# Start-up schedule of the fused attention and mixture-of-experts kernel: SBUF layout, weight splitting on Pool, and the engine order of the first two steps

A Trainium2 kernel in raw Bass, reviewed for correctness before it was run.

## The reference

~~~python
import numpy as np
import jax
import jax.numpy as jnp
def _softmax(x, axis=-1):
    return jax.nn.softmax(x, axis=axis)
def _gelu(x):
    return jax.nn.gelu(x, approximate=True)
def _silu(x):
    return jax.nn.silu(x)
def _sigmoid(x):
    return jax.nn.sigmoid(x)
def _layernorm(x, axis=-1, eps=1e-05):
    m = jnp.mean(x, axis=axis, keepdims=True)
    v = jnp.var(x, axis=axis, keepdims=True)
    return (x - m) / jnp.sqrt(v + eps)
def _scatter_add(tgt, idx, src, axis=0):
    return tgt.at[idx].add(src)
def _segment_sum(src, seg, n):
    return jax.ops.segment_sum(src, seg, n)
kernel_name = 'mk_sandwich_d1_jaxref_r4_fd27de'
def setup_inputs(seed: int=0):
    np.random.seed(seed)
    _w = jnp.asarray
    def _L0_attn_setup():
        import jax, jax.numpy as jnp
        import numpy as np
        key = jax.random.key(seed)
        k1, k2, k3 = jax.random.split(key, 3)
        B, L, D = (8, 1024, 256)
        s = 1.0 / np.sqrt(D)
        return {'x': jax.random.normal(k1, (B, L, D), dtype=jnp.float32), 'Wg': jax.random.normal(k2, (D, D), dtype=jnp.float32) * s, 'bg': jnp.zeros((D,), dtype=jnp.float32), 'Wo': jax.random.normal(k3, (D, D), dtype=jnp.float32) * s, 'bo': jnp.zeros((D,), dtype=jnp.float32)}
    _L0_attn_in = _L0_attn_setup()
    def _L0_ffn_setup():
        import jax, jax.numpy as jnp
        import numpy as np
        E = 8
        C = 320
        D = 256
        H = 1024
        B, S = (4, 512)
        key = jax.random.key(seed)
        ks = jax.random.split(key, 12)
        sc = 0.02
        return {'input': jax.random.normal(ks[0], (B, S, D), jnp.float32), 'router_w': jax.random.normal(ks[1], (D, E), jnp.float32) * sc, 'router_b': jnp.zeros((E,), jnp.float32), 'w1': jax.random.normal(ks[2], (E, D, H), jnp.float32) * sc, 'b1': jnp.zeros((E, H), jnp.float32), 'w2': jax.random.normal(ks[3], (E, H, D), jnp.float32) * sc, 'b2': jnp.zeros((E, D), jnp.float32), 'ow1': jax.random.normal(ks[4], (D, H), jnp.float32) * sc, 'ob1': jnp.zeros((H,), jnp.float32), 'ow2': jax.random.normal(ks[5], (H, D), jnp.float32) * sc, 'ob2': jnp.zeros((D,), jnp.float32)}
    _L0_ffn_in = _L0_ffn_setup()
    _d = {'L0_attn_x': _L0_attn_in['x'], 'L0_attn_Wg': _L0_attn_in['Wg'], 'L0_attn_bg': _L0_attn_in['bg'], 'L0_attn_Wo': _L0_attn_in['Wo'], 'L0_attn_bo': _L0_attn_in['bo'], 'L0_ffn_router_w': _L0_ffn_in['router_w'], 'L0_ffn_router_b': _L0_ffn_in['router_b'], 'L0_ffn_w1': _L0_ffn_in['w1'], 'L0_ffn_b1': _L0_ffn_in['b1'], 'L0_ffn_w2': _L0_ffn_in['w2'], 'L0_ffn_b2': _L0_ffn_in['b2'], 'L0_ffn_ow1': _L0_ffn_in['ow1'], 'L0_ffn_ob1': _L0_ffn_in['ob1'], 'L0_ffn_ow2': _L0_ffn_in['ow2'], 'L0_ffn_ob2': _L0_ffn_in['ob2']}
    _x0 = _d['L0_attn_x']
    _d['L0_attn_x'] = jax.random.normal(jax.random.fold_in(jax.random.key(seed), 1), (16, 1024, 256), dtype=_x0.dtype)
    del _x0
    return _d
def reference(L0_attn_x, L0_attn_Wg, L0_attn_bg, L0_attn_Wo, L0_attn_bo, L0_ffn_router_w, L0_ffn_router_b, L0_ffn_w1, L0_ffn_b1, L0_ffn_w2, L0_ffn_b2, L0_ffn_ow1, L0_ffn_ob1, L0_ffn_ow2, L0_ffn_ob2):
    def _L0_attn_ref(x, Wg, bg, Wo, bo):
        import jax, jax.numpy as jnp
        import numpy as np
        g = jax.nn.sigmoid(jnp.einsum('bld,ed->ble', x, Wg) + bg)
        a = 1.0 - g
        b = g * x
        def combine(c1, c2):
            a1, b1 = c1
            a2, b2 = c2
            return (a2 * a1, a2 * b1 + b2)
        _, h = jax.lax.associative_scan(combine, (a, b), axis=1)
        return jnp.einsum('bld,ed->ble', h, Wo) + bo
    def _L0_ffn_ref(input, router_w, router_b, w1, b1, w2, b2, ow1, ob1, ow2, ob2):
        import jax, jax.numpy as jnp
        import numpy as np
        E = 8
        C = 320
        D = 256
        H = 1024
        B, S = (4, 512)
        Bq, Sq, Dq = input.shape
        N = Bq * Sq
        xf = input.reshape(N, Dq)
        probs = jax.nn.softmax(xf @ router_w + router_b, axis=-1)
        eid = jnp.argmax(probs, axis=-1)
        onehot = jax.nn.one_hot(eid, E, dtype=xf.dtype)
        rank = (jnp.cumsum(onehot, axis=0)[jnp.arange(N), eid] - 1.0).astype(jnp.int32)
        valid = rank < C
        pos = jnp.where(valid, rank, 0)
        vmask = valid.astype(xf.dtype)[:, None]
        buf = jnp.zeros((E, C, Dq), xf.dtype).at[eid, pos].add(xf * vmask)
        h = jax.nn.relu(jnp.einsum('ecd,edh->ech', buf, w1) + b1[:, None, :])
        y = jnp.einsum('ech,ehd->ecd', h, w2) + b2[:, None, :]
        y_tok = y[eid, pos] * vmask
        yov = jax.nn.relu(xf @ ow1 + ob1) @ ow2 + ob2
        out = y_tok + yov * (1.0 - vmask)
        return out.reshape(Bq, Sq, Dq)
    x = L0_attn_x
    x = x + _layernorm(_L0_attn_ref(_layernorm(x, axis=-1), L0_attn_Wg, L0_attn_bg, L0_attn_Wo, L0_attn_bo), axis=-1)
    x = x + _layernorm(_L0_ffn_ref(_layernorm(x, axis=-1), L0_ffn_router_w, L0_ffn_router_b, L0_ffn_w1, L0_ffn_b1, L0_ffn_w2, L0_ffn_b2, L0_ffn_ow1, L0_ffn_ob1, L0_ffn_ow2, L0_ffn_ob2), axis=-1)
    return x
_drawn_inputs = setup_inputs
def setup_inputs(seed=0):
    import zlib
    import numpy as np
    out = dict(_drawn_inputs(seed))
    spreads = {'L0_attn_bg': (0.0, 0.1),
     'L0_attn_bo': (0.0, 0.1),
     'L0_ffn_router_b': (0.0, 0.1),
     'L0_ffn_b1': (0.0, 0.1),
     'L0_ffn_b2': (0.0, 0.1),
     'L0_ffn_ob1': (0.0, 0.1),
     'L0_ffn_ob2': (0.0, 0.1)}
    factors = {}
    for name, (base, spread) in spreads.items():
        noise = np.random.default_rng([zlib.crc32(name.encode()), seed]).standard_normal(out[name].shape)
        drawn = base * np.exp(spread * noise) if base else spread * noise
        out[name] = jnp.asarray(drawn.astype(out[name].dtype))
    for name, factor in factors.items():
        out[name] = (out[name] * factor).astype(out[name].dtype)
    return out
~~~

## The kernel before

This version passed the check below.

Parts that the change does not touch are left out, as marked.

~~~python
from contextlib import ExitStack
import concourse.bass as bass
from concourse import mybir
ALU = mybir.AluOpType
ACT = mybir.ActivationFunctionType
F32 = mybir.dt.float32
F32R = mybir.dt.float32r
BF16 = mybir.dt.bfloat16
I32 = mybir.dt.int32
AX_X = mybir.AxisListType.X
P = 128
D = 256
DC = D // P
H = 1024
HC = H // P
E = 8
C = 320
TG = 4
GT = TG * P
ROW = D + 3
PITCH = 260
ET = -(-C // P)
QUAD = P // TG
EPS = 1e-5
NOWHERE = 1.0e6
TIE = 2.0 ** -25
# ... lines 27 to 36 left out
def sandwich_kernel(nc, x, Wg, bg, Wo, bo, router_w, router_b, w1, b1, w2, b2, ow1, ob1, ow2, ob2, out):
    B, L, _ = x.shape
    N = B * L
    NG = N // GT
    assert L == 2 * GT and Wg.shape == (D, D) and w1.shape == (E, D, H)
    out_rows = out.rearrange("b l d -> (b l) d")
    with ExitStack() as ctx:
        def sb(name, shape, dt=F32):
            return ctx.enter_context(nc.sbuf_tensor(name, shape, dt))
        def sem(name):
            return ctx.enter_context(nc.semaphore(name))
        def sems(name):
            return [sem(f"{name}{v}") for v in range(2)]
        xbuf = nc.dram_tensor("xbuf", [E * C, ROW], F32).ap()
        stage = sb("stage", [P, 2, 2048])
        WgT = [sb(f"WgT_{p}", [P, DC, D], F32R) for p in ("hi", "lo")]
        WoT = [sb(f"WoT_{p}", [P, DC, D], F32R) for p in ("hi", "lo")]
        rw = sb("rw", [P, DC, 2 * E], F32R)
        rw_raw = sb("rw_raw", [P, DC, 2 * E])
        W1 = [[sb(f"W1_{p}{v}", [P, DC, H], F32R) for p in ("hi", "lo")] for v in range(2)]
        W2 = [[sb(f"W2_{p}{v}", [P, HC, D], F32R) for p in ("hi", "lo")] for v in range(2)]
        bias_rows = sb("bias_rows", [P, P])
        biasT = sb("biasT", [P, P])
        neg_bg = sb("neg_bg", [P, DC])
        bo_b = sb("bo_b", [P, D])
        ob2_b = sb("ob2_b", [P, D])
        b2_b = sb("b2_b", [P, E, D])
        rb_b = sb("rb_b", [P, E])
        OB1 = E * HC
        BG = OB1 + HC
        ident = sb("ident", [P, P])
        upto = sb("upto", [P, P], BF16)
        ones = sb("ones", [P, P], BF16)
        first = sb("first", [P, E])
        row0 = sb("row0", [P, E])
        mhalf = sb("mhalf", [P, TG])
        zrow = sb("zrow", [P, ROW])
        warm = sb("warm", [P, 1])
        id_int = sb("id_int", [P, 2, TG], I32)
        xin = [sb(f"xin{v}", [P, TG, D]) for v in range(2)]
        xe = [xin[v][:].rearrange("p t d -> p (t d)")[:, 0:ET * PITCH].rearrange("p (t d) -> p t d", d=PITCH)
              for v in range(2)]
        tok = sb("tok", [P, TG, D])
        ngx = sb("ngx", [P, DC, GT])
        xnT_hi = sb("xnT_hi", [P, DC, GT], F32R)
        xnT_lo = sb("xnT_lo", [P, DC, GT], F32R)
        keep = sb("keep", [P, DC, GT])
        hst = [sb(f"hst{v}", [P, DC, GT]) for v in range(2)]
        hst_hi = sb("hst_hi", [P, DC, GT], F32R)
        hst_lo = sb("hst_lo", [P, DC, GT], F32R)
        att = sb("att", [P, TG, D])
        x1 = [sb(f"x1_{v}", [P, TG, PITCH]) for v in range(2)]
        tok2 = sb("tok2", [P, TG, D])
        xfT_hi = sb("xfT_hi", [P, DC, GT], F32R)
        xfT_lo = sb("xfT_lo", [P, DC, GT], F32R)
        hid = [sb(f"hid{v}", [P, GT]) for v in range(2)]
        hid_hi = [sb(f"hid_hi{r}", [P, GT], F32R) for r in range(4)]
        hid_lo = [sb(f"hid_lo{r}", [P, GT], F32R) for r in range(4)]
        late = [W1[0][p][:].rearrange("p c h -> p (c h)") for p in range(2)]
        def hid_of(j, p, tail=False):
            if tail and j >= 4:
                return late[p][:, (j - 4) * GT:(j - 3) * GT]
            return (hid_hi, hid_lo)[p][j % 4]
        ysb = sb("ysb", [P, TG, D])
        outt = [sb(f"outt{v}", [P, TG, D]) for v in range(2)]
        def by_feature(buf):
            return buf[:].rearrange("p t d -> p (t d)").rearrange("p (c n) -> p c n", c=DC)
        W_raw = [outt[n][:, DC:2 * DC, :] for n in range(2)]
        xn_raw = [by_feature(ysb), by_feature(tok2)]
        xf_raw = by_feature(ysb)
        st = [sb(f"st{k}", [P, TG, 6]) for k in range(4)]
        mv = [sb(f"mv{k}", [P, TG, 2]) for k in range(4)]
        veps = [sb(f"veps{k}", [P, TG]) for k in range(4)]
        nmean = [sb(f"nmean{k}", [P, TG]) for k in range(4)]
        rstd = {k: sb(f"rstd{k}", [P, TG]) for k in (0, 1, 3)}
        nmr = {k: sb(f"nmr{k}", [P, TG]) for k in (0, 1, 3)}
        lgT = sb("lgT", [P, P])
        lg = [sb(f"lg{k}", [P, TG, E]) for k in range(3)]
        lmax = sb("lmax", [P, TG])
        cand = sb("cand", [P, TG, E])
        cmax = sb("cmax", [P, TG])
        oh = sb("oh", [P, TG, E], BF16)
        seen = sb("seen", [P, E], BF16)
        seen_g = sb("seen_g", [P, E])
        rk = [sb(f"rk{k}", [P, TG, E]) for k in range(4)]
        slot = sb("slot", [P, TG])
        idx = [sb(f"idx{v}", [P, TG], I32) for v in range(2)]
        oidx = [sb(f"oidx{v}", [P, ET], I32) for v in range(2)]
        psT = ctx.enter_context(nc.psum_tensor("psT", [P, DC, GT], F32))
        psA = ctx.enter_context(nc.psum_tensor("psA", [P, 2, GT], F32))
        psH = ctx.enter_context(nc.psum_tensor("psH", [P, 2, GT], F32))
        psY = ctx.enter_context(nc.psum_tensor("psY", [P, 2, GT], F32))
# ... lines 129 to 217 left out
        def _(sp):
# ... lines 219 to 236 left out
            sp.wait_ge(s_rw_z, 1)
            sp.dma_start(rw_raw[:, :, 0:E], router_w.rearrange("(c p) e -> p c e", p=P)).then_inc(s_w["rw"], 16)
            sp.wait_ge(s_w["ow2"], 16)
            sp.wait_ge(s_w["ow1"], 16)
            sp.dma_start(b2_b[:], b2.partition_broadcast(P)).then_inc(s_w["b2"], 16)
            sp.wait_ge(s_const, 1)
            sp.dma_start(xbuf.rearrange("(n p) c -> p n c", p=P),
                         zrow[:].unsqueeze(1).to_broadcast([P, E * C // P, ROW])).then_inc(s_xbuf0, 16)
            def load_w1(e):
                i, v = e
# ... lines 247 to 257 left out
            def step(i, u):
# ... lines 259 to 261 left out
                if live(far, NG):
                    sp.wait_ge(s_x1, cnt(nxt, 1, 1))
                    load(far)
            sp.wait_ge(s_x1, 1)
            load((1, 0))
            step(0, 0)
# ... lines 268 to 278 left out
            def load_rows(e):
# ... lines 280 to 283 left out
                sp.dma_start(xe[v][:, 0:C // P, 0:ROW], rows[0:full].rearrange("(t p) c -> p t c", p=P))\
                    .then_inc(s_xe[v], 16)
                sp.dma_start(xe[v][0:C - full, C // P, 0:ROW], rows[full:C]).then_inc(s_xe[v], 16)
            sp.wait_ge(s_we_hi, 4)
            sp.wait_ge(s_we_lo, 4)
# ... lines 289 to 314 left out
        def _(pool):
# ... lines 316 to 318 left out
            pool.memset(mhalf[:], -0.5)
            pool.memset(zrow[:], 0.0).then_inc(s_pc, 1)
            pool.wait_ge(s_pc, 3)
            pool.affine_select(out=ident[:], in_=ident[:], compare_op=ALU.not_equal, fill=1.0, base=0,
# ... lines 323 to 327 left out
            pool.iota(row0[:], pattern=[[C, E]], base=-1, channel_multiplier=0, allow_small_or_imprecise_dtypes=True)
            pool.iota(id_int[:], pattern=[[GT, 2], [P, TG]], base=0, channel_multiplier=1).then_inc(s_const, 1)
            pool.wait_ge(s_const, 1)
            for v in range(2):
                pool.tensor_copy(x1[v][:, :, D:D + 1], id_int[:, v, :].unsqueeze(2)).then_inc(s_id, 1)
            def deviation(k, g, n, extra=0, t0=0):
                pool.wait_ge(s_ve[k], cnt(g, 1, 1) + extra)
                pool.tensor_tensor(rstd[k][:, t0:n], veps[k][:, t0:n], mhalf[:, t0:n], ALU.pow).then_inc(s_rs[k], 1)
                pool.wait_ge(s_rs[k], cnt(g, 1, 1) + extra)
                pool.tensor_tensor(nmr[k][:, t0:n], nmean[k][:, t0:n], rstd[k][:, t0:n], ALU.mult).then_inc(s_nm[k], 1)
# ... lines 338 to 383 left out
            def state_lo(g):
                i, v = g
                pool.wait_ge(s_wo, cnt(g, 2, 0))
                for c in range(DC):
                    pool.wait_ge(s_h_hi, cnt(g, 2, c + 1))
                    pool.tensor_tensor(hst_lo[:, c, :], hst[v][:, c, :], hst_hi[:, c, :].bitcast(F32), ALU.subtract)\
                        .then_inc(s_h_lo, 1)
            def step(i, u):
                prev, now, nxt, far = grp(i, u, -1), grp(i, u, 0), grp(i, u, 1), grp(i, u, 2)
                if live(prev, NG):
                    deviation(3, prev, TG, t0=sure(prev))
                if live(far, NG):
                    norm0(far)
                if live(nxt, NG):
                    deviation(1, nxt, TG)
                    renumber(nxt)
                    norm2(nxt)
                if live(now, NG):
                    dispatch(now, range(TG))
                if live(far, NG):
                    state_lo(far)
            def overflow_lo(m, q):
                W = (W1, W2)[m]
                for half in range(2):
                    cols = slice(q * 1024 + half * 512, q * 1024 + (half + 1) * 512)
                    hi = W[1][0][:].rearrange("p a b -> p (a b)")[:, cols]
                    dst = W[1][1][:].rearrange("p a b -> p (a b)")[:, cols]
                    pool.wait_ge(s_ow_hi, 2 * m + q + 1)
                    pool.tensor_tensor(dst, stage[:, m, cols], hi.bitcast(F32), ALU.subtract).then_inc(s_ow_lo, 1)
            def first_step(now, nxt, far):
                deviation(1, nxt, TG)
                norm0(far)
                deviation2(nxt)
                dispatch(now, range(TG))
                state_lo(far)
            def second_step(prev, now, nxt, far):
                norm0(far)
                deviation(3, prev, TG, t0=sure(prev))
                deviation(1, nxt, TG)
                renumber(nxt)
                norm2(nxt)
                dispatch(now, range(TG))
                state_lo(far)
            deviation(0, (0, 0), TG)
            deviation(0, (0, 1), TG)
            overflow_lo(0, 0)
            deviation(1, (0, 0), TG)
            overflow_lo(0, 1)
            deviation2((0, 0))
            overflow_lo(1, 0)
            overflow_lo(1, 1)
            pool.wait_ge(s_xbuf0, 16)
            first_step((0, 0), (0, 1), (1, 0))
            second_step((0, 0), (0, 1), (1, 0), (1, 1))
            with pool.Fori(1, NG // 2 - 1) as i:
                for u in range(2):
                    step(i, u)
            for u in range(2):
                step(NG // 2 - 1, u)
            def keep_rows(e):
                i, v = e
                if live(grp(i, v, -2), E):
                    pool.wait_ge(s_out, cnt(grp(i, v, -2), 1, 1) + NG)
# ... lines 447 to 451 left out
                pool.sem_inc(s_held, 1)
                pool.tensor_copy(x1[v][:, 0:ET, 0:D + 1], xe[v][:, 0:ET, 0:D + 1]).then_inc(s_pre, 1)
            def rows_of(e):
                i, v = e
# ... lines 456 to 458 left out
                pool.sem_inc(s_held, 1)
                pool.tensor_copy(oidx[v][:].unsqueeze(2), x1[v][:, 0:ET, D:D + 1]).then_inc(s_oidx, 1)
            def store_tile(v, t):
                n = min(P, C - t * P)
# ... lines 463 to 472 left out
            def last_deviation(t):
                e, c = (E // 2 - 1, 1), slice(t, t + 1)
                pool.wait_ge(s_ve[3], cnt(e, 1, 1) + NG + t)
                pool.tensor_tensor(rstd[3][:, c], veps[3][:, c], mhalf[:, c], ALU.pow).then_inc(s_rs[3], 1)
            def last_store(t):
                pool.wait_ge(s_oidx, cnt((E // 2 - 1, 1), 1, 1))
# ... lines 479 to 513 left out
        def _(act):
# ... lines 515 to 523 left out
            act.wait_ge(s_wT, 3)
            act.activation(biasT[:], psH[:, 0, 0:P], ACT.Copy).then_inc(s_biasT, 1)
            def relu(g, j, n, bias, base=0, at=0, tail=False):
                act.wait_ge(s_l1, cnt(g, HC, j + 1) + base)
                act.wait_ge(s_hid_lo, cnt(g, HC, max(j - 1, 0)) + base)
                act.activation(hid[j % 2][:, at:n], psH[:, j % 2, at:n], ACT.Relu, bias=bias).then_inc(s_hid, 1)
                act.wait_ge(s_hid, cnt(g, HC, j + 1) + base)
                if not tail:
                    act.wait_ge(s_l2, cnt(g, HC, max(j - 3, 0)) + base)
                act.activation(hid_of(j, 0, tail)[:, at:n], hid[j % 2][:, at:n], ACT.Copy).then_inc(s_hid_hi, 1)
            def norm1(g):
                act.wait_ge(s_nm[1], cnt(g, 1, 1))
                act.wait_ge(s_att, cnt(g, 2, 2))
                for t in range(TG):
                    last = act.activation(att[:, t, :], att[:, t, :], ACT.Identity, bias=nmr[1][:, t:t + 1],
                                          scale=rstd[1][:, t:t + 1])
                last.then_inc(s_u, 1)
            def norm3(g, n, base=0, t0=0):
                act.wait_ge(s_nm[3], cnt(g, 1, 1) + base)
# ... lines 543 to 552 left out
            def sigmoid(g):
                act.wait_ge(s_scan, cnt(g, 2, 0))
                for c in range(DC):
                    act.wait_ge(s_gate, cnt(g, 2, c + 1))
                    act.activation(keep[:, c, :], psA[:, c, :], ACT.Sigmoid, bias=neg_bg[:, c:c + 1], scale=-1.0)\
                        .then_inc(s_keep, 1)
            def state_hi(g, cs=range(DC)):
                i, v = g
                act.wait_ge(s_wo, cnt(g, 2, 0))
                for c in cs:
                    act.wait_ge(s_scan, cnt(g, 2, c + 1))
                    act.activation(hst_hi[:, c, :], hst[v][:, c, :], ACT.Copy).then_inc(s_h_hi, 1)
            def xf_hi(g, n, base=0, turned=psT):
                act.wait_ge(s_l1, cnt(g, HC, 0) + HC * base)
                act.wait_ge(s_lgT, cnt(g, 1, 0) if not base else NG)
                for c in range(DC):
                    act.wait_ge(s_T1, cnt(g, 2, c + 1) + 2 * base)
                    act.activation(xfT_hi[:, c, 0:n], turned[:, c, 0:n], ACT.Copy).then_inc(s_xf_hi, 1)
            def logits_out(g):
                act.wait_ge(s_lgT, cnt(g, 1, 1))
# ... lines 573 to 586 left out
            def step(i, u):
                now, nxt, far = grp(i, u, 0), grp(i, u, 1), grp(i, u, 2)
                run, up, ahead = live(now, NG), live(nxt, NG), live(far, NG)
                def hidden(js):
                    if run:
                        for j in js:
# ... lines 593 to 615 left out
                if ahead:
                    state_hi(far)
            def first_step(now, nxt, far):
                def relu_whole(j):
                    act.wait_ge(s_l1, j + 1)
                    if j >= 2:
                        act.wait_ge(s_l2, j - 1)
                    at = sure(now) * P
                    act.activation(hid[j % 2][:, at:GT], psH[:, j % 2, at:GT], ACT.Relu,
                                   bias=biasT[:, OB1 + j:OB1 + j + 1]).then_inc(s_hid, 1)
                relu_whole(0)
                logits_out(now)
                relu_whole(1)
                norm1(nxt)
                for j in range(2, 7):
                    relu_whole(j)
                xn_hi(far)
                relu_whole(7)
                sigmoid(far)
                xf_hi(nxt, GT, turned=psH)
            def second_step(prev, now, nxt, far):
                def hidden(*js):
                    for j in js:
                        relu(now, j, GT, biasT[:, OB1 + j:OB1 + j + 1])
                hidden(0)
                logits_out(now)
                hidden(1)
                state_hi(nxt)
                hidden(2)
                norm3(prev, TG, t0=sure(prev))
                hidden(3, 4)
                xn_hi(far)
                norm1(nxt)
                hidden(5)
                sigmoid(far)
                hidden(6, 7)
                xf_hi(nxt, GT)
                state_hi(far)
            def overflow_hi(m, q):
                dst = (W1, W2)[m][1][0][:].rearrange("p a b -> p (a b)")
                act.wait_ge(s_w[("ow1", "ow2")[m]], 16)
                act.activation(dst[:, q * 1024:(q + 1) * 1024], stage[:, m, q * 1024:(q + 1) * 1024], ACT.Copy)\
                    .then_inc(s_ow_hi, 1)
# ... lines 659 to 673 left out
            def turned_hi(n, W):
                act.wait_ge(s_wT_raw, n + 1)
                act.activation(W[0][:], W_raw[n], ACT.Copy).then_inc(s_wT_hi, 1)
            xn_copy((0, 0), (0,))
            act.wait_ge(s_biasT, 2)
            sigmoid((0, 0))
            first_norm0((0, 1))
            overflow_hi(0, 0)
            overflow_hi(0, 1)
            xn_copy((0, 1), (0, 1))
            turned_hi(0, WgT)
            sigmoid((0, 1))
            norm1((0, 0))
            turned_hi(1, WoT)
            overflow_hi(1, 0)
            overflow_hi(1, 1)
            act.wait_ge(s_w["rw"], 16)
            act.activation(rw[:, :, 0:E], rw_raw[:, :, 0:E], ACT.Copy).then_inc(s_rw_hi, 1)
            xf_copy((0, 0))
            first_step((0, 0), (0, 1), (1, 0))
            second_step((0, 0), (0, 1), (1, 0), (1, 1))
            with act.Fori(1, NG // 2 - 1) as i:
                for u in range(2):
                    step(i, u)
            for u in range(2):
# ... lines 699 to 727 left out
        def _(dve):
            dve.memset(bias_rows[:], 0.0).then_inc(s_bias_z, 1)
            dve.memset(seen[:], 0.0).then_inc(s_seen, 1)
            dve.memset(warm[:], 0.0).then_inc(s_warm, 1)
            dve.memset(lgT[:], 0.0).then_inc(s_lgT_z, 1)
            dve.memset(rw_raw[:], 0.0).then_inc(s_rw_z, 1)
            dve.sem_inc(s_xn_lo, 2 * DC)
            dve.sem_inc(s_xf_lo, DC)
# ... lines 736 to 758 left out
            def stats0(g):
                read_rows0(g)
                moments(0, g, TG)
            def xn_lo(g):
                dve.wait_ge(s_gate, cnt(g, 2, 0))
                for c in range(DC):
                    dve.wait_ge(s_xn_hi, cnt(g, 2, c + 1))
                    dve.tensor_tensor(xnT_lo[:, c, :], psT[:, c, :], xnT_hi[:, c, :].bitcast(F32), ALU.subtract)\
                        .then_inc(s_xn_lo, 1)
            def recurrence(g, cs=range(DC)):
                i, v = g
                if live(grp(i, v, -2), NG):
                    dve.wait_ge(s_h_lo, cnt(grp(i, v, -2), 2, 2))
                for c in cs:
                    gated(g, c)
                    scanned(g, c)
            def gated(g, c):
                dve.wait_ge(s_keep, cnt(g, 2, c + 1))
                dve.scalar_tensor_tensor(out=ngx[:, c, :], in0=keep[:, c, :], scalar=-1.0, in1=psT[:, c, :],
                                         op0=ALU.add, op1=ALU.mult).then_inc(s_ngx, 1)
            def scanned(g, c):
                i, v = g
                if v == 1:
                    dve.wait_ge(s_scan, cnt(g, 2, 0))
                dve.wait_ge(s_ngx, cnt(g, 2, c + 1))
                carry = hst[0][:, c, GT - 1:GT] if v == 1 else 0.0
                dve.tensor_tensor_scan(hst[v][:, c, :], keep[:, c, :], ngx[:, c, :], carry, ALU.mult,
                                       ALU.subtract).then_inc(s_scan, 1)
            def attended(g):
                for a in range(2):
                    dve.wait_ge(s_wo, cnt(g, 2, a + 1))
                    dve.tensor_tensor(att[:, 2 * a:2 * a + 2, :], psA_t[:, 2 * a:2 * a + 2, :],
                                      bo_b[:].unsqueeze(1).to_broadcast([P, 2, D]), ALU.add).then_inc(s_att, 1)
            def stats1(g):
                dve.wait_ge(s_att, cnt(g, 2, 2))
                stats(1, lambda t: att[:, t, :], g, TG)
            def residual1(g):
                i, v = g
                if live(grp(i, v, -2), NG):
                    dve.wait_ge(s_scat[v], landed(grp(i, v, -2), TG))
                    dve.wait_ge(s_out, cnt(grp(i, v, -2), 1, 1))
                dve.wait_ge(s_u, cnt(g, 1, 1))
                dve.tensor_tensor(x1[v][:, :, 0:D], att[:], xin[v][:], ALU.add).then_inc(s_x1, 1)
            def residual2(g):
                i, v = g
                dve.wait_ge(s_z, cnt(g, 1, 1))
# ... lines 805 to 809 left out
            def read_rows2a(g):
                dve.wait_ge(s_x1, cnt(g, 1, 1))
                read_rows(2, lambda t: x1[g[1]][:, t, 0:D], TG)
            def stats2(g):
                read_rows2a(g)
                moments(2, g, TG)
            def xf_lo(g, n, base=0, turned=psT):
                for c in range(DC):
                    dve.wait_ge(s_xf_hi, cnt(g, 2, c + 1) + 2 * base)
                    dve.tensor_tensor(xfT_lo[:, c, 0:n], turned[:, c, 0:n], xfT_hi[:, c, 0:n].bitcast(F32),
                                      ALU.subtract).then_inc(s_xf_lo, 1)
            def choose(g):
                def link(n):
                    dve.wait_ge(s_rt, cnt(g, 6, n))
# ... lines 824 to 842 left out
                dve.tensor_tensor(oh[:], cand[:], cmax[:].unsqueeze(2).to_broadcast([P, TG, E]), ALU.is_equal)\
                    .then_inc(s_oh, 1)
            def place(g):
                i, v = g
                def link(n):
# ... lines 848 to 913 left out
            def last_result(e, t):
                dve.wait_ge(s_l2, cnt(e, HC, 3 + t + 1) + EL1)
                dve.tensor_tensor(ysb[:, t, :], last_sum[t], b2_b[:, e[0] * 2 + e[1], :], ALU.add).then_inc(s_y, 1)
                dve.wait_ge(s_y, cnt(e, 2, 0) + 2 * NG + t + 1)
                dve.bn_stats(st[3][:, t, :], ysb[:, t, :]).then_inc(s_st[3], 1)
                dve.wait_ge(s_st[3], cnt(e, 1, 1) + NG + t)
                dve.bn_aggr(mv[3][:, t, :], st[3][:, t, :]).then_inc(s_ag[3], 1)
                dve.wait_ge(s_ag[3], cnt(e, 1, 1) + NG + t)
                dve.tensor_scalar(veps[3][:, t:t + 1], mv[3][:, t, 1:2], EPS, None, ALU.add).then_inc(s_ve[3], 1)
                dve.tensor_scalar(ysb[:, t, :], ysb[:, t, :], mv[3][:, t, 0:1], None, ALU.subtract).then_inc(s_tail_z, 1)
            def last_out(e, t):
# ... lines 925 to 927 left out
                dve.scalar_tensor_tensor(out=outt[v][:, t, :], in0=ysb[:, t, :], scalar=rstd[3][:, t:t + 1],
                                         in1=x1[v][:, t, 0:D], op0=ALU.mult, op1=ALU.add).then_inc(s_tail_out, 1)
            def last_rows(e):
                i, v = e
# ... lines 932 to 947 left out
            def step(i, u):
                now, nxt, far = grp(i, u, 0), grp(i, u, 1), grp(i, u, 2)
                run, up, ahead = live(now, NG), live(nxt, NG), live(far, NG)
                def low(*js):
                    if run:
                        for j in js:
# ... lines 954 to 989 left out
                if live(next_x, NG):
                    read_rows0(next_x)
                low(7)
                if up:
                    xf_lo(nxt, GT)
                if live(next_x, NG):
                    moments(0, next_x, TG)
                if run and not up:
                    xf_lo((0, 0), C, NG)
                if run:
                    result(now, ob2_b[:].unsqueeze(1), TG, t0=sure(now))
                if run and up:
                    stats3(now, TG, t0=sure(now))
            def first_step(now, nxt, far, next_x):
                attended(nxt)
                dve.sem_inc(s_h_lo, DC)
                stats1(nxt)
                dve.wait_ge(s_rw_hi, 1)
                dve.tensor_tensor(rw[:, :, E:2 * E], rw_raw[:, :, 0:E], rw[:, :, 0:E].bitcast(F32), ALU.subtract)\
                    .then_inc(s_rw_lo, 1)
                turned_lo(0, WgT)
                turned_lo(1, WoT)
                stats0(far)
                residual1(nxt)
                stats2(nxt)
                choose(now)
                norm2(nxt, x1, TG)
                stats0(next_x)
                xn_lo(far)
                place(now)
                xf_lo(nxt, GT, turned=psH)
                for c in range(DC):
                    gated(far, c)
                for c in range(DC):
                    scanned(far, c)
                result(now, ob2_b[:].unsqueeze(1), TG, t0=sure(now))
            def second_step(prev, now, nxt, far, next_x):
                def low(*js):
                    for j in js:
                        lo(now, j, GT)
                low(0, 1)
                choose(now)
                low(2)
                stats3(prev, TG, t0=sure(prev))
                attended(nxt)
                low(3)
                stats1(nxt)
                residual2(prev)
                low(4)
                place(now)
                xn_lo(far)
                residual1(nxt)
                stats2(nxt)
                low(5)
                recurrence(far)
                low(6)
                read_rows0(next_x)
                low(7)
                xf_lo(nxt, GT)
                moments(0, next_x, TG)
                result(now, ob2_b[:].unsqueeze(1), TG)
                stats3(now, TG)
            def turned_lo(n, W):
                dve.wait_ge(s_wT_hi, n + 1)
                dve.tensor_tensor(W[1][:], W_raw[n], W[0][:].bitcast(F32), ALU.subtract)\
                    .then_inc(s_wT_lo, 1)
            def first_rows(k, dst, src, n=1):
                dve.wait_ge(s_nm[k], n)
                for t in range(TG):
# ... lines 1059 to 1061 left out
            stats0((0, 0))
            first_rows(0, tok, xin[0]).then_inc(s_tok, 1)
            dve.wait_ge(s_biasT, 1)
            dve.tensor_scalar(neg_bg[:], biasT[:, BG:BG + DC], -1.0, None, ALU.mult).then_inc(s_biasT, 1)
            dve.wait_ge(s_T0, DC)
            dve.tensor_copy(xn_raw[0][:, 1, :], psT[:, 1, :]).then_inc(s_xn_raw_v, 1)
            stats0((0, 1))
            recurrence((0, 0))
            dve.wait_ge(s_w["bcast"], 48)
            attended((0, 0))
            dve.sem_inc(s_h_lo, DC)
            stats1((0, 0))
            recurrence((0, 1), (0,))
            residual1((0, 0))
            stats2((0, 0))
            recurrence((0, 1), (1,))
            norm2((0, 0), x1, TG)
            dve.wait_ge(s_w["b2"], 16)
            first_step(*(grp(0, 0, k) for k in range(4)))
            second_step(*(grp(0, 0, k) for k in range(5)))
            with dve.Fori(1, NG // 2 - 2) as i:
                for u in range(2):
                    step(i, u)
            for u in range(4):
                step(*grp(NG // 2 - 2, u, 0))
            last_group = (NG // 2 - 1, 1)
            def estep(i, u):
                prev, now, nxt = grp(i, u, -1), grp(i, u, 0), grp(i, u, 1)
                for j in range(HC):
                    lo(now, j, C, EL1, tail=not live(nxt, E))
# ... lines 1092 to 1126 left out
        def _(pe):
            def keep_clock(n):
                for _ in range(n):
                    pe.matmul(psY[:, 0, :], ones[:], ones[:].unsqueeze(1).to_broadcast([P, TG, P]), start=True, stop=True)
# ... lines 1131 to 1139 left out
            pe.wait_ge(s_w["bias"], 48)
            pe.transpose(psH[:, 0, 0:P], bias_rows[:], ident[:]).then_inc(s_wT, 1)
            def split_product(dst, w, ws, r, rs, k, last_k):
                w_hi, w_lo = w[0][ws], w[1][ws]
# ... lines 1144 to 1147 left out
            ALL = slice(None)
# ... lines 1149 to 1157 left out
            def gate(g):
# ... lines 1159 to 1161 left out
                if live(prev, NG):
                    pe.wait_ge(s_att, cnt(prev, 2, 2))
                prev = grp(g[0], g[1], -2)
                if live(prev, NG):
# ... lines 1166 to 1171 left out
            def project(g, tiles=range(TG)):
                pe.wait_ge(s_keep, cnt(g, 2, 2))
                pe.wait_ge(s_h_hi, cnt(g, 2, 2))
                pe.wait_ge(s_h_lo, cnt(g, 2, 2))
                for t in tiles:
                    for k in range(DC):
# ... lines 1178 to 1181 left out
            def transposes1(g, n, base=0):
# ... lines 1183 to 1193 left out
                for c in range(DC):
                    for t in range(n):
                        last = pe.transpose(psT[:, c, t * P:(t + 1) * P], tok2[:, t, c * P:(c + 1) * P], ident[:])
                    last.then_inc(s_T1, 1)
            def first_transposes1(g, turned):
                pe.wait_ge(s_tok2, cnt(g, 1, 1))
                for c in range(DC):
# ... lines 1201 to 1209 left out
            def logits_by_token(g):
                pe.wait_ge(s_lgT_sb, cnt(g, 1, 1))
                pe.sem_inc(s_held_pe, 1)
                pe.transpose(psT[:, 1, 0:P], lgT[:], ident[:]).then_inc(s_lg, 1)
            def rank(g):
                if live(grp(g[0], g[1], 1), NG):
                    pe.wait_ge(s_att, cnt(g, 2, 4))
                pe.wait_ge(s_seen, cnt(g, 1, 1))
                pe.wait_ge(s_oh, cnt(g, 1, 1))
# ... lines 1219 to 1281 left out
            def gate_whole(g):
                if g[1]:
                    pe.wait_ge(s_att, cnt(g, 2, 0))
                for m in range(DC):
                    for k in range(DC):
# ... lines 1287 to 1294 left out
                    last.then_inc(s_gate, 1)
            def project_whole(g, k):
                i, v = g
                pe.wait_ge(s_keep, cnt(g, 2, 2))
                pe.wait_ge(s_scan, cnt(g, 2, k + 1))
                for t in range(TG):
                    last = pe.matmul(psA_t[:, t, :], hst[v][:, k, t * P:(t + 1) * P], W_raw[1][:, k, :],
# ... lines 1302 to 1304 left out
            def first_step(now, nxt, far):
                at = sure(now) * P
                def layer1_whole(j):
                    pe.wait_ge(s_hid, max(j - 1, 0))
                    for k in range(DC):
                        if j == 0:
                            pe.wait_ge(s_xf_raw, k + 1)
                        last = pe.matmul(psH[:, j % 2, at:GT], stage_w1()[:, k, j * P:(j + 1) * P], xf_raw[:, k, at:GT],
                                         start=(k == 0), stop=(k == DC - 1))
                    last.then_inc(s_l1, 1)
                def layer2_whole(j):
                    pe.wait_ge(s_hid, j + 1)
                    for t in range(sure(now), TG):
                        last = pe.matmul(psY_t[:, t, :], hid[j % 2][:, t * P:(t + 1) * P], stage_w2()[:, j, :],
                                         start=(j == 0 and t % 2 == 0), stop=(j == HC - 1), skip_group_check=True)
                    last.then_inc(s_l2, 1)
                pe.wait_ge(s_w["ow1"], 16)
                pe.wait_ge(s_biasT, 1)
                layer1_whole(0)
                pe.wait_ge(s_w["rw"], 16)
                pe.wait_ge(s_ngx, cnt(nxt, 2, 2))
                for k in range(DC):
                    last = pe.matmul(logitsT, rw_raw[:, k, :], xf_raw[:, k, :], start=(k == 0), stop=(k == DC - 1))
                last.then_inc(s_lgT, 1)
                layer1_whole(1)
                logits_by_token(now)
                pe.wait_ge(s_w["ow2"], 16)
                for j in range(2, HC):
                    layer1_whole(j)
                    if j == 5:
                        rank(now)
                    if j == 6:
                        transposes0(far)
                    layer2_whole(j - 2)
                pe.wait_ge(s_wT_lo, 2)
                gate(far)
                pe.wait_ge(s_hid, HC)
                first_transposes1(nxt, psH)
                layer2_whole(HC - 2)
                layer2_whole(HC - 1)
            def second_step(prev, now, nxt, far):
                pe.wait_ge(s_xf_hi, cnt(now, 2, 2))
                pe.wait_ge(s_xf_lo, cnt(now, 2, 2))
                pe.wait_ge(s_ow_lo, 4)
# ... lines 1349 to 1372 left out
            A, B = (0, 0), (0, 1)
            keep_clock(4)
            transposes0(A)
            keep_clock(2)
            pe.wait_ge(s_wT_raw, 2)
            gate_whole(A)
            keep_clock(3)
            project_whole(A, 0)
            project_whole(A, 1)
            pe.wait_ge(s_ngx, cnt(A, 2, 2))
            transposes0(B)
            keep_clock(2)
            gate_whole(B)
            keep_clock(4)
            project_whole(B, 0)
            keep_clock(14)
            project_whole(B, 1)
            first_transposes1(A, psY)
            first_step(A, B, (1, 0))
            second_step(A, B, (1, 0), (1, 1))
            with pe.Fori(1, NG // 2 - 1) as i:
                for u in range(2):
                    step(i, u)
            for u in range(2):
                step(NG // 2 - 1, u)
            def estep(i, u):
                now, nxt = grp(i, u, 0), grp(i, u, 1)
                pe.wait_ge(s_we_lo, cnt(now, 8, 4))
                pe.wait_ge(s_xf_hi, cnt(now, 2, 2) + 2 * NG)
# ... lines 1402 to 1435 left out
_INS = ["L0_attn_x", "L0_attn_Wg", "L0_attn_bg", "L0_attn_Wo", "L0_attn_bo", "L0_ffn_router_w", "L0_ffn_router_b",
        "L0_ffn_w1", "L0_ffn_b1", "L0_ffn_w2", "L0_ffn_b2", "L0_ffn_ow1", "L0_ffn_ob1", "L0_ffn_ow2", "L0_ffn_ob2"]
def kernel(**inputs):
# ... lines 1439 to 1443 left out
    for name in _INS:
        a = np.ascontiguousarray(inputs[name])
        arrays[name] = a
        args.append(nc.dram_tensor(name, a.shape, mybir.dt.from_np(a.dtype), kind="ExternalInput").ap())
    args.append(nc.dram_tensor("out", arrays["L0_attn_x"].shape, F32, kind="ExternalOutput").ap())
# ... lines 1449 to 1452 left out
~~~

## The change

The change shortens the hand-scheduled start of the kernel. The first group's attention normalisation moves from ScalarE to VectorE. The Pool splits of the overflow weights are spread out and each is tied to a point of VectorE or ScalarE progress. Group B's second projection moves behind the first overflow matmul, and the two opening steps are reordered so that routing, ranking and the next gates start sooner. SBUF tensors are reordered without changing their sizes.

~~~diff
--- before.py
+++ after.py
@@ -47,33 +47,24 @@
             return ctx.enter_context(nc.semaphore(name))
         def sems(name):
             return [sem(f"{name}{v}") for v in range(2)]
         xbuf = nc.dram_tensor("xbuf", [E * C, ROW], F32).ap()
+        st = [sb(f"st{k}", [P, TG, 6]) for k in range(4)]
         stage = sb("stage", [P, 2, 2048])
         WgT = [sb(f"WgT_{p}", [P, DC, D], F32R) for p in ("hi", "lo")]
         WoT = [sb(f"WoT_{p}", [P, DC, D], F32R) for p in ("hi", "lo")]
-        rw = sb("rw", [P, DC, 2 * E], F32R)
-        rw_raw = sb("rw_raw", [P, DC, 2 * E])
         W1 = [[sb(f"W1_{p}{v}", [P, DC, H], F32R) for p in ("hi", "lo")] for v in range(2)]
         W2 = [[sb(f"W2_{p}{v}", [P, HC, D], F32R) for p in ("hi", "lo")] for v in range(2)]
         bias_rows = sb("bias_rows", [P, P])
         biasT = sb("biasT", [P, P])
-        neg_bg = sb("neg_bg", [P, DC])
         bo_b = sb("bo_b", [P, D])
         ob2_b = sb("ob2_b", [P, D])
         b2_b = sb("b2_b", [P, E, D])
-        rb_b = sb("rb_b", [P, E])
         OB1 = E * HC
         BG = OB1 + HC
         ident = sb("ident", [P, P])
         upto = sb("upto", [P, P], BF16)
         ones = sb("ones", [P, P], BF16)
-        first = sb("first", [P, E])
-        row0 = sb("row0", [P, E])
-        mhalf = sb("mhalf", [P, TG])
-        zrow = sb("zrow", [P, ROW])
-        warm = sb("warm", [P, 1])
-        id_int = sb("id_int", [P, 2, TG], I32)
         xin = [sb(f"xin{v}", [P, TG, D]) for v in range(2)]
         xe = [xin[v][:].rearrange("p t d -> p (t d)")[:, 0:ET * PITCH].rearrange("p (t d) -> p t d", d=PITCH)
               for v in range(2)]
         tok = sb("tok", [P, TG, D])
@@ -84,9 +75,8 @@
         hst = [sb(f"hst{v}", [P, DC, GT]) for v in range(2)]
         hst_hi = sb("hst_hi", [P, DC, GT], F32R)
         hst_lo = sb("hst_lo", [P, DC, GT], F32R)
         att = sb("att", [P, TG, D])
-        x1 = [sb(f"x1_{v}", [P, TG, PITCH]) for v in range(2)]
         tok2 = sb("tok2", [P, TG, D])
         xfT_hi = sb("xfT_hi", [P, DC, GT], F32R)
         xfT_lo = sb("xfT_lo", [P, DC, GT], F32R)
         hid = [sb(f"hid{v}", [P, GT]) for v in range(2)]
@@ -103,9 +93,19 @@
             return buf[:].rearrange("p t d -> p (t d)").rearrange("p (c n) -> p c n", c=DC)
         W_raw = [outt[n][:, DC:2 * DC, :] for n in range(2)]
         xn_raw = [by_feature(ysb), by_feature(tok2)]
         xf_raw = by_feature(ysb)
-        st = [sb(f"st{k}", [P, TG, 6]) for k in range(4)]
+        x1 = [sb(f"x1_{v}", [P, TG, PITCH]) for v in range(2)]
+        rw = sb("rw", [P, DC, 2 * E], F32R)
+        rw_raw = sb("rw_raw", [P, DC, 2 * E])
+        neg_bg = sb("neg_bg", [P, DC])
+        rb_b = sb("rb_b", [P, E])
+        first = sb("first", [P, E])
+        row0 = sb("row0", [P, E])
+        mhalf = sb("mhalf", [P, TG])
+        zrow = sb("zrow", [P, ROW])
+        warm = sb("warm", [P, 1])
+        id_int = sb("id_int", [P, 2, TG], I32)
         mv = [sb(f"mv{k}", [P, TG, 2]) for k in range(4)]
         veps = [sb(f"veps{k}", [P, TG]) for k in range(4)]
         nmean = [sb(f"nmean{k}", [P, TG]) for k in range(4)]
         rstd = {k: sb(f"rstd{k}", [P, TG]) for k in (0, 1, 3)}
@@ -401,21 +401,24 @@
                 if live(now, NG):
                     dispatch(now, range(TG))
                 if live(far, NG):
                     state_lo(far)
-            def overflow_lo(m, q):
+            def overflow_lo(m, q, beside, n):
                 W = (W1, W2)[m]
                 for half in range(2):
                     cols = slice(q * 1024 + half * 512, q * 1024 + (half + 1) * 512)
                     hi = W[1][0][:].rearrange("p a b -> p (a b)")[:, cols]
                     dst = W[1][1][:].rearrange("p a b -> p (a b)")[:, cols]
                     pool.wait_ge(s_ow_hi, 2 * m + q + 1)
+                    pool.wait_ge(beside, n)
                     pool.tensor_tensor(dst, stage[:, m, cols], hi.bitcast(F32), ALU.subtract).then_inc(s_ow_lo, 1)
             def first_step(now, nxt, far):
+                overflow_lo(1, 0, s_att, cnt(nxt, 2, 1))
                 deviation(1, nxt, TG)
                 norm0(far)
                 deviation2(nxt)
                 dispatch(now, range(TG))
+                overflow_lo(1, 1, s_keep, cnt(far, 2, 1))
                 state_lo(far)
             def second_step(prev, now, nxt, far):
                 norm0(far)
                 deviation(3, prev, TG, t0=sure(prev))
@@ -425,14 +428,12 @@
                 dispatch(now, range(TG))
                 state_lo(far)
             deviation(0, (0, 0), TG)
             deviation(0, (0, 1), TG)
-            overflow_lo(0, 0)
+            overflow_lo(0, 0, s_scan, 2)
             deviation(1, (0, 0), TG)
-            overflow_lo(0, 1)
+            overflow_lo(0, 1, s_x1, 1)
             deviation2((0, 0))
-            overflow_lo(1, 0)
-            overflow_lo(1, 1)
             pool.wait_ge(s_xbuf0, 16)
             first_step((0, 0), (0, 1), (1, 0))
             second_step((0, 0), (0, 1), (1, 0), (1, 1))
             with pool.Fori(1, NG // 2 - 1) as i:
@@ -625,26 +626,27 @@
                                    bias=biasT[:, OB1 + j:OB1 + j + 1]).then_inc(s_hid, 1)
                 relu_whole(0)
                 logits_out(now)
                 relu_whole(1)
+                relu_whole(2)
                 norm1(nxt)
-                for j in range(2, 7):
+                for j in range(3, 6):
                     relu_whole(j)
                 xn_hi(far)
+                relu_whole(6)
                 relu_whole(7)
                 sigmoid(far)
                 xf_hi(nxt, GT, turned=psH)
             def second_step(prev, now, nxt, far):
                 def hidden(*js):
                     for j in js:
                         relu(now, j, GT, biasT[:, OB1 + j:OB1 + j + 1])
                 hidden(0)
+                state_hi(nxt)
                 logits_out(now)
-                hidden(1)
-                state_hi(nxt)
-                hidden(2)
+                hidden(1, 2, 3)
                 norm3(prev, TG, t0=sure(prev))
-                hidden(3, 4)
+                hidden(4)
                 xn_hi(far)
                 norm1(nxt)
                 hidden(5)
                 sigmoid(far)
@@ -682,9 +684,8 @@
             overflow_hi(0, 1)
             xn_copy((0, 1), (0, 1))
             turned_hi(0, WgT)
             sigmoid((0, 1))
-            norm1((0, 0))
             turned_hi(1, WoT)
             overflow_hi(1, 0)
             overflow_hi(1, 1)
             act.wait_ge(s_w["rw"], 16)
@@ -1000,27 +1001,27 @@
                     result(now, ob2_b[:].unsqueeze(1), TG, t0=sure(now))
                 if run and up:
                     stats3(now, TG, t0=sure(now))
             def first_step(now, nxt, far, next_x):
-                attended(nxt)
-                dve.sem_inc(s_h_lo, DC)
-                stats1(nxt)
                 dve.wait_ge(s_rw_hi, 1)
                 dve.tensor_tensor(rw[:, :, E:2 * E], rw_raw[:, :, 0:E], rw[:, :, 0:E].bitcast(F32), ALU.subtract)\
                     .then_inc(s_rw_lo, 1)
                 turned_lo(0, WgT)
                 turned_lo(1, WoT)
+                attended(nxt)
+                dve.sem_inc(s_h_lo, DC)
+                stats1(nxt)
                 stats0(far)
+                choose(now)
                 residual1(nxt)
                 stats2(nxt)
-                choose(now)
+                place(now)
+                xn_lo(far)
                 norm2(nxt, x1, TG)
                 stats0(next_x)
-                xn_lo(far)
-                place(now)
-                xf_lo(nxt, GT, turned=psH)
                 for c in range(DC):
                     gated(far, c)
+                xf_lo(nxt, GT, turned=psH)
                 for c in range(DC):
                     scanned(far, c)
                 result(now, ob2_b[:].unsqueeze(1), TG, t0=sure(now))
             def second_step(prev, now, nxt, far, next_x):
@@ -1033,15 +1034,15 @@
                 stats3(prev, TG, t0=sure(prev))
                 attended(nxt)
                 low(3)
                 stats1(nxt)
-                residual2(prev)
+                place(now)
                 low(4)
-                place(now)
                 xn_lo(far)
                 residual1(nxt)
+                low(5)
                 stats2(nxt)
-                low(5)
+                residual2(prev)
                 recurrence(far)
                 low(6)
                 read_rows0(next_x)
                 low(7)
@@ -1070,13 +1071,16 @@
             dve.wait_ge(s_w["bcast"], 48)
             attended((0, 0))
             dve.sem_inc(s_h_lo, DC)
             stats1((0, 0))
-            recurrence((0, 1), (0,))
+            gated((0, 1), 0)
+            first_rows(1, att, att).then_inc(s_u, 1)
             residual1((0, 0))
             stats2((0, 0))
-            recurrence((0, 1), (1,))
+            gated((0, 1), 1)
+            scanned((0, 1), 0)
             norm2((0, 0), x1, TG)
+            scanned((0, 1), 1)
             dve.wait_ge(s_w["b2"], 16)
             first_step(*(grp(0, 0, k) for k in range(4)))
             second_step(*(grp(0, 0, k) for k in range(5)))
             with dve.Fori(1, NG // 2 - 2) as i:
@@ -1320,8 +1324,9 @@
                     last.then_inc(s_l2, 1)
                 pe.wait_ge(s_w["ow1"], 16)
                 pe.wait_ge(s_biasT, 1)
                 layer1_whole(0)
+                project_whole(nxt, 1)
                 pe.wait_ge(s_w["rw"], 16)
                 pe.wait_ge(s_ngx, cnt(nxt, 2, 2))
                 for k in range(DC):
                     last = pe.matmul(logitsT, rw_raw[:, k, :], xf_raw[:, k, :], start=(k == 0), stop=(k == DC - 1))
@@ -1330,11 +1335,11 @@
                 logits_by_token(now)
                 pe.wait_ge(s_w["ow2"], 16)
                 for j in range(2, HC):
                     layer1_whole(j)
+                    if j == 4:
+                        rank(now)
                     if j == 5:
-                        rank(now)
-                    if j == 6:
                         transposes0(far)
                     layer2_whole(j - 2)
                 pe.wait_ge(s_wT_lo, 2)
                 gate(far)
@@ -1383,11 +1388,10 @@
             transposes0(B)
             keep_clock(2)
             gate_whole(B)
             keep_clock(4)
+            keep_clock(24)
             project_whole(B, 0)
-            keep_clock(14)
-            project_whole(B, 1)
             first_transposes1(A, psY)
             first_step(A, B, (1, 0))
             second_step(A, B, (1, 0), (1, 1))
             with pe.Fori(1, NG // 2 - 1) as i:
~~~

## The check

The check is the build for the chip, then a run in the instruction-level simulator with its race detector on. The run must end, and the outputs must be finite and agree with the reference within bounds. The ways it can end:

A. it passes
B. a data race: two accesses to the same memory (SBUF, PSUM or DRAM) that nothing orders, a PSUM bank conflict among them
C. a semaphore race: a wait that different increments can meet, or an increment or clear that is not ordered with a wait and can change what the wait sees
D. deadlock or hang: instructions wait on each other for ever, whether the build finds the cycle, the simulator stops, or the run times out
E. NaN or inf turns up in an output or on the way
F. wrong values: finite, but they differ from the reference by more than the check allows
G. a read of memory that was never written or still holds another tile's data, or an access out of bounds
H. the build refuses the kernel: no space, an operand or instruction that the hardware rules do not allow, or a check of the builder such as low-precision accumulation
I. the chip stops the program with an error

## The review, before the run

Groups are A=(0,0), B=(0,1), then (1,0), (1,1). From its uses, `cnt(g, per, n)` is read as per × group number + n.

**SBUF order.** The same tensors with the same shapes are allocated, so the total is unchanged, roughly 204 KiB per partition. No view built early (`xe`, `late`, `W_raw`, `xn_raw`, `xf_raw`) names a moved tensor. Safe.

**`s_u` and `att`.** `first_rows(1, att, att)` follows `stats1((0, 0))`, which waits `s_att` ≥ 2, and it should wait `s_nm[1]` ≥ 1 itself. It raises `s_u` to 1. ScalarE's next increment is `norm1(nxt)`, behind `s_att` ≥ 4, which VectorE produces after its own wait on `s_u`. The two incrementing engines are ordered.

**`tok2` as `xn_raw[1]`.** `norm2((0, 0), x1, TG)` overwrites it. `gated((0, 1), 1)` comes first and needs `s_keep` 4, hence both gate matmuls. Safe.

**`psA`.** `project_whole(nxt, 1)` now sits behind transposes into `psY` and matmuls into `psH`. Nothing touches `psA` between the two halves of the sum. `attended(nxt)` waits on `s_wo`, and `rank(now)` waits `s_att` 4.

**`psT`.** `transposes0(far)` moves to j=5 but still follows `rank(now)`, which waits on `s_oh`. `choose(now)` has therefore finished reading the logits.

**First step, ring counts.** `layer1_whole(4)` needs `s_hid` 3, and `relu_whole(2)` now precedes `norm1(nxt)`. `layer1_whole(5)` needs `s_hid` 4, which comes after `norm1(nxt)`. That needs `deviation(1, nxt, TG)` and `stats1(nxt)`, and neither depends on later PE work. No cycle.

**Overflow splits.** There are still four calls with two increments each, in the same order, so `s_ow_lo` 4 still means W1 is complete. The conditions `s_scan` 2, `s_x1` 1, `s_att` 3 and `s_keep` 5 are all produced without the Pool work behind them. The last read of `stage[:, 1]` is later than before. The expert load that reuses `stage` is not shown, so a small race risk remains.

**Second step, VectorE.** This is the least trustworthy place. It runs with prev=A, now=B, nxt=(1,0), far=(1,1). The old order put `residual2(prev)` before `residual1(nxt)`. The new order is `place(now)`, `low(4)`, `xn_lo(far)`, `residual1(nxt)`, `low(5)`, `stats2(nxt)`, `residual2(prev)`.

`residual1` writes `x1[v]`, which has two buffers, and (1,0) reuses `x1[0]` from A. Its guard is `if live(grp(i, v, -2), NG):`. For (1,0) the group two back is A, which is live, so VectorE executes `dve.wait_ge(s_out, cnt(grp(i, v, -2), 1, 1))`, that is `s_out` ≥ 1.

`s_out` counts one per group when the output sum has consumed `x1`. Pool's `keep_rows` waits on the same semaphore before reusing `x1[v]`. The instruction that forms this sum for A is in `residual2((0, 0))`, now three calls later in the same in-order VectorE stream. Its increment line is not shown, but no other visible code could supply it. `s_out` is still 0 when `residual1((1, 0))` waits, so VectorE waits for its own later instruction.

The other engines then drain to a stop. `low(5)` never issues, so ScalarE's `relu` for j=7 cannot see `s_hid_lo` reach cnt(B, 8, 6) = 14. PE and Pool then starve. The first step escapes because B has no live group two back. The steady `step` is not altered in this respect.

If the guard were absent, `x1[0]` would be overwritten before A's residual was formed. The order is wrong either way, and the existing guard turns it into a hang.

**Numerics.** The moved normalisation should be the same scale-and-add, and no dtype changes.

Chances: A 5%, B 4%, C 1%, D 87%, E 0.5%, F 1%, G 0.5%, H 0.5%, I 0.5%.

Forecast: D.

## The result

The version deadlocked.

~~~text
DeadlockException: Deadlock detected!
simulate(): machine quiescent with 32 timeline(s) still parked — deadlock:
  core 0 I-2304: parked on SemWait { wait: SyncWait { sync_type: semaphore, id: 189, ant_name: Some("s_out"), wait_mode: sem_ge_imm, wait_value: Some(1), wait_reg: None }, receive_overhead_ns: 11 }
  core 0 I-377: parked on SemWait { wait: SyncWait { sync_type: semaphore, id: 142, ant_name: Some("s_ve2"), wait_mode: sem_ge_imm, wait_value: Some(3), wait_reg: None }, receive_overhead_ns: 35 }
  core 0 I-379: parked on DeviceAcquire { device: Engine { engine: Pool, component: WAIT_STAGE }, role: OTHER, parts: DeviceParts { mask: 65535, mode: 0 } }
  core 0 I-382: parked on DeviceAcquire { device: Engine { engine: Pool, component: WAIT_STAGE }, role: OTHER, parts: DeviceParts { mask: 65535, mode: 0 } }
  core 0 I-4234: parked on DeviceAcquire { device: Engine { engine: PE, component: WAIT_STAGE }, role: OTHER, parts: DeviceParts { mask: 65535, mode: 0 } }
  core 0 I-4234: parked on SemWait { wait: SyncWait { sync_type: semaphore, id: 185, ant_name: Some("s_hid_lo"), wait_mode: sem_ge_imm, wait_value: Some(14), wait_reg: None }, receive_overhead_ns: 29 }
  core 0 I-4235: parked on DeviceAcquire { device: Engine { engine: PE, component: WAIT_STAGE }, role: OTHER, parts: DeviceParts { mask: 65535, mode: 0 } }
  core 0 I-4236: parked on DeviceAcquire { device: Engine { engine: PE, component: WAIT_STAGE }, role: OTHER, parts: DeviceParts { mask: 65535, mode: 0 } }
  core 0 I-4237: parked on DeviceAcquire { device: Engine { engine: PE, component: WAIT_STAGE }, role: OTHER, parts: DeviceParts { mask: 65535, mode: 0 } }
  core 0 I-4238: parked on DeviceAcquire { device: Engine { engine: PE, component: WAIT_STAGE }, role: OTHER, parts: DeviceParts { mask: 65535, mode: 0 } }
  core 0 I-4239: parked on DeviceAcquire { device: Engine { engine: PE, component: WAIT_STAGE }, role: OTHER, parts: DeviceParts { mask: 65535, mode: 0 } }
  core 0 I-4240: parked on DeviceAcquire { device: Engine { engine: PE, component: WAIT_STAGE }, role: OTHER, parts: DeviceParts { mask: 65535, mode: 0 } }
  core 0 I-4241: parked on DeviceAcquire { device: Engine { engine: PE, component: WAIT_STAGE }, role: OTHER, parts: DeviceParts { mask: 65535, mode: 0 } }
  core 0 I-4247: parked on DeviceAcquire { device: Engine { engine: PE, component: WAIT_STAGE }, role: O
~~~

## The repair

A later version passed the same check. Against the failing version:

~~~diff
--- before.py
+++ after.py
@@ -1031,23 +1031,23 @@
                 low(0, 1)
                 choose(now)
                 low(2)
                 stats3(prev, TG, t0=sure(prev))
                 attended(nxt)
                 low(3)
                 stats1(nxt)
                 place(now)
                 low(4)
+                residual2(prev)
                 xn_lo(far)
                 residual1(nxt)
                 low(5)
                 stats2(nxt)
-                residual2(prev)
                 recurrence(far)
                 low(6)
                 read_rows0(next_x)
                 low(7)
                 xf_lo(nxt, GT)
                 moments(0, next_x, TG)
                 result(now, ob2_b[:].unsqueeze(1), TG)
                 stats3(now, TG)
             def turned_lo(n, W):
~~~

## Which parts matter

Each of these was run through the same check:

- only the part of the repair at lines 1040 to 1040 (from `xn_lo(far)`) of the failing version: failed with a data race ("RaceCondition: Single-core race (core 0) / WRITE(outt0) without proper synchronization with prior op READ(outt0) that updates s_st_out0 to 16, but this WRITE only waited on s_st_out0 >= 0. The prior op is SDMA packets on HWDGE queue of SP (qSPDynamicHW) engines 0,1,2,3,4,5,6,7,8,9,10,11,12,13,14,15 (#19 on engine 0). / Prior Instruction I-82 :  SP DMACopy wait:S[s_out]>=1 out=[dt.float32@out_set+65536:[[256, 128], [32768, 2], [1, 256]]] in=[dt.float32@outt0_set+512:[[1024, 128], [256, 2], [1, 256]]] queue=qSPDynamicHW mode=Copy oob_is_err=True cce_op=Alu")
- only the part of the repair at lines 1044 to 1044 (from `residual2(prev)`) of the failing version: deadlocked, as before

## Why

**The fault.** In `second_step` on VectorE, the change moved `residual2(prev)` behind `residual1(nxt)`. The call is `second_step(*(grp(0, 0, k) for k in range(5)))`, so prev is A=(0,0), now is B=(0,1) and nxt is (1,0).

The order in the failing code is:

- `place(now)`, `low(4)`, `xn_lo(far)`
- `residual1(nxt)`, the waiter
- `low(5)`, `stats2(nxt)`
- `residual2(prev)`, the holder

`residual1((1, 0))` is about to overwrite `x1[0]`, which still holds A's rows. A is two groups back and live, so it runs `dve.wait_ge(s_out, cnt(grp(i, v, -2), 1, 1))`. For group number 0 that is `s_out` ≥ 1. The first increment of `s_out` belongs to A's output sum in `residual2`, which comes later in the same in-order stream. VectorE therefore waits for an instruction it can only issue after the wait. The cycle needs no second engine.

**How the message follows.** I-2304 is parked on `s_out` with value 1. The tool does not name its engine. Its number lies between the Pool entries (I-377 to I-382) and the PE entries (from I-4234), which fits VectorE code.

Two other lines are consequences. Both counts lie behind `residual1(nxt)` in VectorE's order:

- Pool's I-377 waits for `s_ve2` ≥ 3. This is the third group, (1,0), whose value comes from `stats2(nxt)`.
- I-4234, also listed at the PE wait stage, waits for `s_hid_lo` ≥ 14. This is 8 × 1 + 6, the sixth split of B, which `low(5)` makes.

**The repair.** It moves `residual2(prev)` to just after `low(4)`, ahead of `residual1(nxt)`. A's `x1[0]` is then read and `s_out` raised before the guard is reached. This cures the fault: the guard stays, and the producer again precedes it, as in the version before the change. ScalarE runs `norm3(prev, ...)` before `hidden(4)`, so the value that `residual2` waits for with `s_z` is already queued ahead of the work that `low(4)` consumes.

**What the parts show.**

- Inserting the early call alone ended the reported deadlock but left two calls. The run stopped on a race: a write of `outt0` against the SP store that reads it after `S[s_out]>=1`. The store had started, so `s_out` had reached 1. The second `residual2(prev)` is the natural writer: it would write A's output buffer again without waiting for A's store.
- Deleting the late call alone deadlocked as before. Nothing then raises `s_out` ahead of the guard.

The insertion removes the deadlock, and the deletion stops the output being formed twice. Both are needed.

**What has nothing to do with it.** The repaired version keeps the SBUF reordering, the `overflow_lo` waits, the `first_step` changes, the ScalarE and PE moves and the start-up changes, and it passes. Within `second_step`, the early `place(now)` and the later `stats2(nxt)` also stay.

**Not settled.** Most of the body of `residual2`, where the `s_out` increment is taken to be, is among the lines left out. That it is the source rests on the part runs and the visible order. The lines of `norm3` taken to raise `s_z` are left out too. The printed list is cut off before all 32 parked timelines are shown. Returning `residual2(prev)` to its old place before `place(now)` was not run in the new order.

## On a chip

A chip would hang too, because the wait on `s_out` can only be met by a later instruction of the same engine's stream. The Trainium skill's page "Debugging Trainium Hangs" lists an unsatisfiable set of semaphore waits as a usual cause of kernel hangs and describes the execution timeout that follows. No chip run is shown.

## The review in hindsight

The review chose D and named the cause. The step that decided it was evaluating the guard in `residual1` for (1,0): the group two back is A, which is live, so the wait is `s_out` ≥ 1. It then placed `residual2((0, 0))` "now three calls later in the same in-order VectorE stream". It also explained why `first_step` escapes: B has no group two back.

It marked the `s_out` increment as not shown and inferred it from what the semaphore protects. The part runs bear this out.

Its statement that ScalarE's `relu` for j=7 needs `s_hid_lo` to reach 14 agrees with the code, and so does the missing producer, `low(5)`. The printed list shows the same count awaited by I-4234, which also appears at the PE wait stage. The review did not name that direct consumer, and no printed entry names ScalarE.

## What to carry to other kernels

When calls are reordered within one engine's stream, list for each moved call the semaphores it raises, and check that no call it now follows waits, directly or through another engine, for a count that needs those increments. A guard on a double buffer is a likely place: evaluate it for the first group that reuses the buffer, since earlier groups skip it. When the repair is a move, remove the old call as well; here inserting the early call alone ended the deadlock, but with the old call left behind the run stopped on a race with the output store.
